# Patch embedding, selective-scan block and two gated MLPs, chunked in two

A Trainium2 kernel in raw Bass, and a series of changes to it. Each change is traced through the code, then its result is given.

The batch is cut into two chunks of T = 320 columns, and each chunk's scan is cut into 32 units of four states each. `schedule()` lists, per unit, the projection, norm and MLP steps that run beside the scan, and every engine walks that list, all but PE taking some of the steps one or two slots late. For each unit GpSimd fills a slot of `hs`, ScalarE writes the decays into `da`, the Vector engine scans and multiplies by C, which PE has broadcast into `cps`, and the states are summed by PE in chunk 0 and by the Vector engine in chunk 1. The MLP weights stream through `wraw` and are split into high and low halves in `ws`. Semaphore counts order all of it, with `bank_full` and `bank_free` guarding the PSUM banks in `work`.

## The inputs

The reference program's inputs, by name, type and shape:

~~~text
x: float32 [64, 750, 1]
L0_tok_W: float32 [512, 128]
L0_tok_b: float32 [512]
L0_attn_rms1_w: float32 [512]
L0_attn_in_proj_w: float32 [2688, 512]
L0_attn_dt_proj_w: float32 [1024, 128]
L0_attn_dt_proj_b: float32 [1024]
L0_attn_A_log: float32 [1024, 16]
L0_attn_D_skip: float32 [1024]
L0_attn_out_proj_w: float32 [512, 1024]
L0_attn_rms2_w: float32 [512]
L0_attn_gate_w: float32 [2048, 512]
L0_attn_up_w: float32 [2048, 512]
L0_attn_down_w: float32 [512, 2048]
L0_ffn_w_gate: float32 [2048, 512]
L0_ffn_w_up: float32 [2048, 512]
L0_ffn_w_down: float32 [512, 2048]
~~~

## The kernel

This version passes the check below.

~~~python
from contextlib import ExitStack
import concourse.bass as bass
from concourse import mybir
F32 = mybir.dt.float32
F32R = mybir.dt.float32r
ALU = mybir.AluOpType
ACT = mybir.ActivationFunctionType
P = 128
BATCH, SERIES = 64, 750
PATCH, HOP = 128, 64
STEPS = (SERIES // HOP) - 1
D = 512
DI = 1024
XB = 256
NS = 16
HID = 2048
EPS = 1e-5
NCH = 2
CB = BATCH // NCH
T = CB * STEPS
KD = D // P
KI = DI // P
HT = HID // P
NQ = 4
QU = NS // NQ
UNITS = KI * QU
BANK = 512
IN_DT, IN_X, IN_B, IN_CZ = 0, 1, 3, 5
IN_TILES = 5 + 2 * KI
IN_GROUPS = [(0, 5), (5, 9), (9, 13), (13, 17), (17, 21)]
S_TOKB, S_DTB, S_DSKIP, S_W1, S_W2 = 0, 4, 12, 20, 24
S_ALOG = 28
S_PICKX = S_ALOG + KI * NS
S_IDENT = S_PICKX + P
S_COLS = S_IDENT + P
NH, NB, ND, NC, NG = 3, 3, 2, 2, 4
HALVED = (1, 3)
WSLOT = 2 * D
DVE_SHARE = 6
NRAW, NW = 4, 3
HH = HT // 2
SPLITS = 4 * (HH + KD)
LOADS = KD + SPLITS
def a_steps(c):
    norm = [("tok", c), ("ln1_mean", c), ("ln1_var", c), ("rms1", c)]
    tiles = [[("dtp", c, m), ("xs", c, m), ("in_c", c, m), ("in_z", c, m)] for m in range(KI)]
    first = [("in_dt", c), ("in_b", c, 0), ("in_x", c, 0), ("in_b", c, 1), ("in_x", c, 1)]
    return norm, first, tiles
def m_steps(c):
    s = [("out", c, o) for o in range(KD)] + [("rms2", c)]
    for mlp in range(2):
        if mlp == 1:
            s += [("ln2_mean", c), ("ln2_var", c)]
        for half in range(2):
            s += [("gu", c, mlp, half, j) for j in range(HH)] + [("down", c, mlp, half, o) for o in range(KD)]
    return s
def schedule():
    norm0, first0, tiles0 = a_steps(0)
    norm1, first1, tiles1 = a_steps(1)
    dtp, xs, in_c, in_z = tiles0[0]
    slots = [(None, norm0 + first0[0:3] + [dtp, xs, in_c, in_z]), (None, first0[3:])]
    bg = [half for t in tiles0[1:] for half in (t[0::2], t[1::2])]
    bg += [norm1[0:2], norm1[2:3], norm1[3:4], first1]
    bg += [half for t in tiles1[:KI - 1] for half in (t[0::2], t[1::2])]
    assert len(bg) == UNITS
    slots += list(enumerate(bg))
    steps = m_steps(0)
    dtp, xs, in_c, in_z = tiles1[KI - 1]
    first = [[in_c, in_z] + steps[0:1], steps[1:2] + [dtp], steps[2:3], steps[3:4] + [xs], steps[4:5]]
    rest, left = steps[5:], UNITS - len(first)
    for u, bg in enumerate(first):
        slots.append((UNITS + u, bg))
    for u in range(left):
        slots.append((UNITS + len(first) + u, rest[len(rest) * u // left:len(rest) * (u + 1) // left]))
    slots.append((None, m_steps(1)))
    return slots
MIXFROM = 36
LATE = ("dtp", "xs", "in_c", "in_z", "out")
def late(slots, lag):
    def lag_of(i, s):
        return lag if i == 1 or (s[0] in LATE and slots[i][0] is not None) else 0
    return [(unit, [s for j in range(max(0, i - lag), i + 1) for s in slots[j][1] if lag_of(j, s) == i - j])
            for i, (unit, _) in enumerate(slots)]
def work_bank_uses():
    uses, counts, turn, banks = {}, [0] * NG, 0, NG - 1
    for unit, steps in schedule():
        if unit == UNITS:
            banks, turn = NG, NG - 1
        for s in steps:
            names = {"tok": [("tok", s[1], k) for k in range(KD)],
                     "gu": [(s, "gate"), (s, "up")]}.get(s[0], [s])
            for n in names:
                b = turn % banks
                uses[n] = (b, counts[b])
                counts[b] += 1
                turn += 1
    return uses
def build(nc, patches, tok_w, small, pick, w_in, w_dt, w_stream, out):
    slots = schedule()
    uses = work_bank_uses()
    silus = {s: i for i, s in enumerate(s for _, steps in slots for s in steps if s[0] in ("in_z", "gu"))}
    readers = [s for _, steps in slots for s in steps if s[0] in ("out", "gu", "down")]
    load_of = {s: i for i, s in enumerate(readers)}
    split_loads = [i for i, s in enumerate(readers) if s[0] != "out"]
    split_of = {readers[i]: k for k, i in enumerate(split_loads)}
    c_dram = nc.dram_tensor("c_rows", (NCH * KI, 2, P, T), F32, kind="Internal").ap()
    b_dram = nc.dram_tensor("b_rows", (NCH, XB, T), F32, kind="Internal").ap()
    with ExitStack() as ctx:
        def sb(name, shape, dtype=F32):
            return ctx.enter_context(nc.sbuf_tensor(name, shape, dtype))
        def sem(name):
            return ctx.enter_context(nc.semaphore(name))
        sm = sb("sm", [P, S_COLS])
        a_neg = sb("a_neg", [P, KI * NS])
        mean_w = sb("mean_w", [P, P])
        pick_c = sb("pick_c", [P, NQ * P], F32R)
        h = sb("h", [P, NCH, KD, T])
        a = sb("a", [P, NCH, KD, T])
        sq = sb("sq", [P, KD, T])
        xv = sq[:, 0:2, :]
        bs = sq[:, 2:4, :]
        rstd_ln = sb("rstd_ln", [P, T])
        rstd = sb("rstd", [P, T])
        dt = sb("dt", [P, KI, T])
        xf = sb("xf", [P, KI, T])
        z = sb("z", [P, KI, T])
        yg = sb("yg", [P, KI, T])
        c_part = sb("c_part", [P, 2, T], F32R)
        c_st = sb("c_st", [P, NC, 2, T], F32R)
        pair = sb("pair", [P, 2, T])
        sp_u, sp_l = pair[:, 0, :], pair[:, 1, :]
        gt = pair
        sp_e = sb("sp_e", [P, T])
        gs = sp_e
        th = sb("th", [P, 2, T])
        dtx = sb("dtx", [P, 2, T])
        bb = sb("bb", [P, NB, NQ * T])
        da = sb("da", [P, ND, NQ * T])
        hs = sb("hs", [P, NH, NQ, T])
        acc = sb("acc", [P, 2, T])
        ysum = sb("ysum", [P, T])
        eps_col = sb("eps_col", [P, 1])
        eps_ap = eps_col[:, :]
        with ExitStack() as prep:
            def sb_prep(name, shape):
                return prep.enter_context(nc.sbuf_tensor(name, shape, F32))
            pat = sb_prep("pat", [P, NCH, T])
            tokw = sb_prep("tokw", [P, D])
            win = sb_prep("win", [P, IN_TILES, D])
            wdt = sb_prep("wdt", [P, DI])
            hn = sb_prep("hn", [P, KD, T])
            dti = sb_prep("dti", [P, T])
            pick_in = sb_prep("pick_in", [P, NQ * P])
        wraw = sb("wraw", [P, NRAW, WSLOT])
        ws = sb("ws", [P, NW, 2, WSLOT], F32R)
        hn2 = sb("hn2", [P, 2, KD, T], F32R)
        gated = sb("gated", [P, 2, HH, T], F32R)
        work = [ctx.enter_context(nc.psum_tensor(f"work{i}", [P, BANK], F32)) for i in range(NG)]
        cps = [ctx.enter_context(nc.psum_tensor(f"c_bcast{i}", [P, 2, BANK], F32)) for i in range(2)]
        pat_loaded, tokw_loaded, small_loaded = sem("pat_loaded"), sem("tokw_loaded"), sem("small_loaded")
        win_loaded = [sem(f"win_loaded{g}") for g in range(len(IN_GROUPS))]
        wdt_loaded = sem("wdt_loaded")
        w_loaded = [sem(f"w_loaded{i}") for i in range(NRAW)]
        w_hi_done, w_lo_pool, w_lo_dve = sem("w_hi_done"), sem("w_lo_pool"), sem("w_lo_dve")
        c_hi_done, c_lo_done, c_stored = sem("c_hi_done"), sem("c_lo_done"), sem("c_stored")
        c_loaded = [sem(f"c_loaded{i}") for i in range(NC)]
        pick_loaded, pick_done = sem("pick_loaded"), sem("pick_done")
        hn2_hi, hn2_lo = sem("hn2_hi"), sem("hn2_lo")
        gated_raw, gated_hi, gated_lo = sem("gated_raw"), sem("gated_hi"), sem("gated_lo")
        bb_loaded = [sem(f"bb_loaded{i}") for i in range(NB)]
        b_stored = sem("b_stored")
        out_stored = sem("out_stored")
        consts_done = sem("consts_done")
        a_neg_exp = sem("a_neg_exp")
        a_neg_done = sem("a_neg_done")
        bank_full = [sem(f"bank_full{i}") for i in range(NG)]
        bank_free = [sem(f"bank_free{i}") for i in range(NG)]
        h_done = sem("h_done")
        centered = sem("centered")
        sq_done = sem("sq_done")
        ln_done = sem("ln_done")
        rstd_done = sem("rstd_done")
        norm_done = sem("norm_done")
        dti_done, xv_done, bs_done = sem("dti_done"), sem("xv_done"), sem("bs_done")
        sp_act = sem("sp_act")
        halved_done, h_summed, sum_done, sum_read = sem("halved_done"), sem("h_summed"), sem("sum_done"), sem("sum_read")
        sp_rest, sp_small = sem("sp_rest"), sem("sp_small")
        dt_ready, x_ready, z_ready = sem("dt_ready"), sem("x_ready"), sem("z_ready")
        th_done, th_used = sem("th_done"), sem("th_used")
        dtx_done, dbx_done, da_done, da_zeroed = sem("dtx_done"), sem("dbx_done"), sem("da_done"), sem("da_zeroed")
        scan_done, h_used, y_done = sem("scan_done"), sem("h_used"), sem("y_done")
        c_full, c_free = sem("c_full"), sem("c_free")
        res_done = sem("res_done")
        h1_done, final_done = sem("h1_done"), sem("final_done")
        dve_chain = sem("dve_chain")
        def bank(name):
            return work[uses[name][0]][:, 0:T]
        def full(eng, name):
            name = (name, "up") if name[0] == "gu" else name
            b, n = uses[name]
            eng.wait_ge(bank_full[b], n + 1)
        def free_of(name):
            return bank_free[uses[name][0]]
        def small_ap(col, i):
            return sm[:, col + i:col + i + 1]
        def norm_index(name, c):
            return [("ln1", 0), ("rms1", 0), ("ln1", 1), ("rms1", 1), ("rms2", 0), ("ln2", 0), ("rms2", 1),
                    ("ln2", 1)].index((name, c))
        def ln_index(name, c):
            return [("ln1", 0), ("ln1", 1), ("ln2", 0), ("ln2", 1)].index((name, c))
        def tile_of(s):
            return HH * (4 * s[1] + 2 * s[2] + s[3]) + s[4]
        def down_step(half, o):
            return ("down", half // 4, half // 2 % 2, half % 2, o)
        def mlp_norm(c, mlp):
            return 2 * c + mlp
        def on_dve(k):
            return k % DVE_SHARE == DVE_SHARE - 1
        def low_part(eng, k):
            n = len([i for i in range(k + 1) if on_dve(i) == on_dve(k)])
            eng.wait_ge(w_lo_dve if on_dve(k) else w_lo_pool, n)
        def splits_at(s):
            if s[0] == "out":
                return range(SPLITS * s[1], SPLITS * s[1] + NW - 1) if s[2] == KD - 1 else []
            if s in split_of and split_of[s] % SPLITS < SPLITS - NW + 1:
                return [split_of[s] + NW - 1]
            return []
        block = ctx.enter_context(nc.Block())
        @block.sync
        def _(sp):
            sp.dma_start(pat[:, :, :], patches).then_inc(pat_loaded, 16)
            sp.dma_start(tokw[:, :], tok_w).then_inc(tokw_loaded, 16)
            sp.dma_start(sm[:, :], small).then_inc(small_loaded, 16)
            sp.dma_start(pick_in[:, :], pick).then_inc(pick_loaded, 16)
            for g, (lo, hi) in enumerate(IN_GROUPS):
                sp.dma_start(win[:, lo:hi, :], w_in[:, lo:hi, :]).then_inc(win_loaded[g], 16)
                if g == 0:
                    sp.dma_start(wdt[:, :], w_dt).then_inc(wdt_loaded, 16)
            def load_b(u):
                c, m, q = u // UNITS, u % UNITS // QU, u % QU
                if u >= NB:
                    sp.wait_ge(dbx_done, u - NB + 1)
                if u % UNITS in (0, UNITS // 2):
                    sp.wait_ge(b_stored, 16 * (2 * c + 2 * m // KI + 1))
                rows = b_dram[c].rearrange("(g n) t -> g (n t)", n=NS)
                for g in range(2):
                    src = rows[2 * m + g:2 * m + g + 1, q * NQ * T:(q + 1) * NQ * T].to_broadcast([64, NQ * T])
                    sp.dma_start(bb[64 * g:64 * g + 64, u % NB, :], src).then_inc(bb_loaded[u % NB], 16)
            def load_c(t):
                sp.wait_ge(c_stored, 16 * (t + 1))
                if t >= NC:
                    sp.wait_ge(c_full, 2 * QU * (t - NC + 1))
                for odd in range(2):
                    for part in range(2):
                        src = c_dram[t, part].rearrange("(k o r) t -> o r k t", o=2, r=32)[odd]
                        lo = 64 * odd + 32 * part
                        sp.dma_start(c_st[lo:lo + 32, t % NC, :, :].bitcast(F32), src).then_inc(c_loaded[t % NC], 16)
            def load_w(i):
                if i >= len(readers):
                    return
                if i == 0:
                    full(sp, ("in_z", 1, 0))
                if i >= NRAW:
                    if readers[i - NRAW][0] == "out":
                        full(sp, readers[i - NRAW])
                    else:
                        low_part(sp, split_of[readers[i - NRAW]])
                sp.dma_start(wraw[:, i % NRAW, :], w_stream[i % LOADS]).then_inc(w_loaded[i % NRAW], 16)
            for unit, steps in late(slots, 1):
                if unit is not None and unit + NB - 1 < NCH * UNITS:
                    load_b(unit + NB - 1)
                for s in steps:
                    if s[0] == "in_b":
                        c, i = s[1:]
                        sp.wait_ge(bs_done, 2 * c + i + 1)
                        sp.dma_start(b_dram[c, i * P:(i + 1) * P, :], bs[:, i, :]).then_inc(b_stored, 16)
                        if c + i == 0:
                            for u in range(NB - 1):
                                load_b(u)
                    if s == ("in_c", 0, 0):
                        load_c(0)
                    if s == ("in_z", 1, 0):
                        for i in range(NRAW):
                            load_w(i)
                    if s in load_of and load_of[s] >= 1:
                        load_w(load_of[s] + NRAW - 1)
                if unit is not None and unit % QU == QU // 2 and unit // QU + 1 < NCH * KI:
                    load_c(unit // QU + 1)
            for c in range(NCH):
                for o in range(KD):
                    sp.wait_ge(final_done, KD * c + o + 1)
                    sp.dma_start(out[o * P:(o + 1) * P, c * T:(c + 1) * T], h[:, c, o, :]).then_inc(out_stored, 16)
            sp.wait_ge(out_stored, 16 * NCH * KD)
        @block.gpsimd
        def _(pool):
            nc.gpsimd.memset(da[:, :, :], 0.0).then_inc(da_zeroed, 1)
            def split_low(k):
                pool.wait_ge(w_hi_done, k + 1)
                nc.gpsimd.tensor_tensor(ws[:, k % NW, 1, :], wraw[:, split_loads[k] % NRAW, :],
                                        ws[:, k % NW, 0, :].bitcast(F32), ALU.subtract).then_inc(w_lo_pool, 1)
            def input_term(u):
                c, m, q = u // UNITS, u % UNITS // QU, u % QU
                t = c * KI + m
                if q == 0:
                    pool.wait_ge(dt_ready, t + 1)
                    pool.wait_ge(x_ready, t + 1)
                    if t >= 2:
                        pool.wait_ge(dbx_done, QU * (t - 1))
                    nc.gpsimd.tensor_tensor(dtx[:, t % 2, :], dt[:, m, :], xf[:, m, :], ALU.mult).then_inc(dtx_done, 1)
                    pool.wait_ge(dtx_done, t + 1)
                pool.wait_ge(bb_loaded[u % NB], 32 * (u // NB + 1))
                if u >= NH:
                    if u - NH < UNITS:
                        pool.wait_ge(h_summed, u - NH + 1)
                    else:
                        pool.wait_ge(h_used, u - NH - UNITS + 1)
                nc.gpsimd.tensor_tensor(hs[:, u % NH, :, :], dtx[:, t % 2, :].unsqueeze(1).to_broadcast([P, NQ, T]),
                                        bb[:, u % NB, :].rearrange("p (n t) -> p n t", t=T),
                                        ALU.mult).then_inc(dbx_done, 1)
            def softplus(c, m):
                i = KI * c + m
                pool.wait_ge(sp_rest, i + 1)
                nc.gpsimd.tensor_tensor(sp_u[:, :], sp_u[:, :], sp_l[:, :], ALU.add).then_inc(sp_small, 1)
                pool.wait_ge(sp_small, i + 1)
                nc.gpsimd.tensor_tensor(dt[:, m, :], dt[:, m, :], sp_u[:, :], ALU.add).then_inc(dt_ready, 1)
            for unit, steps in late(slots, 2):
                if unit is not None:
                    input_term(unit)
                for s in steps:
                    if s[0] == "dtp":
                        softplus(s[1], s[2])
                    for k in splits_at(s):
                        if not on_dve(k):
                            split_low(k)
        @block.scalar
        def _(act):
            tables = [""]
            def log_tables():
                if tables[0] != "log":
                    nc.scalar.preload_act_table_set("natural_log_exp_and_others")
                    tables[0] = "log"
            log_tables()
            act.wait_ge(small_loaded, 16)
            nc.scalar.activation(a_neg[:, :], sm[:, S_ALOG:S_ALOG + KI * NS], ACT.Exp).then_inc(a_neg_exp, 1)
            def decay(u):
                c, m, q = u // UNITS, u % UNITS // QU, u % QU
                if u == 0:
                    act.wait_ge(da_zeroed, 1)
                    act.wait_ge(a_neg_done, 1)
                act.wait_ge(dt_ready, c * KI + m + 1)
                if u >= ND:
                    act.wait_ge(scan_done, u - ND + 1)
                src = dt[:, m, :].rearrange("p (b t) -> p b t", t=STEPS)[:, :, 1:]
                for i in range(NQ):
                    dst = da[:, u % ND, i * T:(i + 1) * T].rearrange("p (b t) -> p b t", t=STEPS)[:, :, 1:]
                    n = m * NS + q * NQ + i
                    last = nc.scalar.activation(dst, src, ACT.Exp, scale=a_neg[:, n:n + 1])
                last.then_inc(da_done, 1)
            def split_high(k):
                i = split_loads[k]
                act.wait_ge(w_loaded[i % NRAW], 16 * (i // NRAW + 1))
                if k >= NW:
                    full(act, readers[split_loads[k - NW]])
                nc.scalar.copy(ws[:, k % NW, 0, :], wraw[:, i % NRAW, :]).then_inc(w_hi_done, 1)
            def hn2_high(c, mlp):
                n, v = mlp_norm(c, mlp), norm_index(("rms2", "ln2")[mlp], c)
                if n >= 1:
                    full(act, ("gu", (n - 1) // 2, (n - 1) % 2, 1, HH - 1))
                for k in range(KD):
                    act.wait_ge(norm_done, KD * v + k + 1)
                    nc.scalar.copy(hn2[:, 0, k, :], sq[:, k, :]).then_inc(hn2_hi, 1)
            def gated_high(n):
                act.wait_ge(gated_raw, n + 1)
                if n % HH == 0 and n >= HH:
                    full(act, down_step(n // HH - 1, KD - 1))
                nc.scalar.copy(gated[:, 0, n % HH, :], gt[:, n % 2, :]).then_inc(gated_hi, 1)
            def squares(x, v, written, count):
                log_tables()
                stored = {2: 2, 4: 4}.get(v, 0)
                if stored:
                    act.wait_ge(b_stored, 16 * stored)
                for k in range(KD):
                    act.wait_ge(written, KD * count + k + 1)
                    nc.scalar.activation(sq[:, k, :], x[:, k, :], ACT.Square).then_inc(sq_done, 1)
            def inverse_root(name, v):
                full(act, name)
                nc.scalar.activation(rstd_ln[:, :], bank(name), ACT.Ln, bias=eps_ap).then_inc(free_of(name), 1)
                act.wait_ge(free_of(name), uses[name][1] + 1)
                if v >= 1:
                    act.wait_ge(norm_done, KD * v)
                nc.scalar.activation(rstd[:, :], rstd_ln[:, :], ACT.Exp, scale=-0.5).then_inc(rstd_done, 1)
            def step(s):
                kind, c = s[0], s[1]
                if kind == "tok":
                    for k in range(KD):
                        full(act, ("tok", c, k))
                        nc.scalar.activation(h[:, c, k, :], bank(("tok", c, k)), ACT.Identity,
                                             bias=small_ap(S_TOKB, k)).then_inc(free_of(("tok", c, k)), 1)
                        act.wait_ge(free_of(("tok", c, k)), uses[("tok", c, k)][1] + 1)
                        act.sem_inc(h_done, 1)
                elif kind == "ln1_var":
                    squares(a[:, c, :, :], norm_index("ln1", c), centered, ln_index("ln1", c))
                    inverse_root(s, norm_index("ln1", c))
                elif kind == "rms1":
                    squares(a[:, c, :, :], norm_index("rms1", c), norm_done, norm_index("ln1", c))
                    inverse_root(s, norm_index("rms1", c))
                elif kind == "rms2":
                    squares(a[:, c, :, :], norm_index("rms2", c), res_done, c)
                    inverse_root(s, norm_index("rms2", c))
                    hn2_high(c, 0)
                elif kind == "ln2_var":
                    squares(a[:, c, :, :], norm_index("ln2", c), centered, ln_index("ln2", c))
                    inverse_root(s, norm_index("ln2", c))
                    hn2_high(c, 1)
                elif kind == "in_c":
                    t = KI * c + s[2]
                    if t >= 1:
                        act.wait_ge(c_stored, 16 * t)
                    full(act, s)
                    nc.scalar.copy(c_part[:, 0, :], bank(s)).then_inc(c_hi_done, 1)
                elif kind in ("in_dt", "in_x", "in_b", "xs"):
                    dst, done = {"in_dt": lambda: (dti[:, :], dti_done), "in_x": lambda: (xv[:, s[2], :], xv_done),
                                 "in_b": lambda: (bs[:, s[2], :], bs_done), "xs": lambda: (xf[:, s[2], :], x_ready)}[kind]()
                    if kind == "xs" and c >= 1:
                        act.wait_ge(y_done, KI * (c - 1) + s[2] + 1)
                    full(act, s)
                    nc.scalar.copy(dst, bank(s)).then_inc(done, 1)
                    act.wait_ge(done, {"in_dt": c + 1, "in_x": 2 * c + s[-1] + 1, "in_b": 2 * c + s[-1] + 1}.get(
                        kind, KI * c + s[-1] + 1))
                    act.sem_inc(free_of(s), 1)
                elif kind == "in_z":
                    silu(s, s)
                elif kind == "dtp":
                    m = s[2]
                    i = KI * c + m
                    if c >= 1:
                        act.wait_ge(y_done, KI * (c - 1) + m + 1)
                    log_tables()
                    if i >= 1:
                        act.wait_ge(dt_ready, i)
                    full(act, s)
                    nc.scalar.activation(dt[:, m, :], bank(s), ACT.Relu, bias=small_ap(S_DTB, m))
                    nc.scalar.activation(sp_u[:, :], bank(s), ACT.Abs, bias=small_ap(S_DTB, m)).then_inc(free_of(s), 1)
                    act.wait_ge(free_of(s), uses[s][1] + 1)
                    nc.scalar.activation(sp_u[:, :], sp_u[:, :], ACT.Exp, scale=-1.0).then_inc(sp_act, 1)
                    act.wait_ge(sp_act, 2 * i + 1)
                    nc.scalar.activation(sp_l[:, :], sp_u[:, :], ACT.Ln, bias=1.0).then_inc(sp_act, 1)
                elif kind == "gu":
                    silu(s, (s, "gate"))
                    n, j = tile_of(s), s[4]
                    if j >= 1:
                        gated_high(n - 1)
                    if j == HH - 1:
                        gated_high(n)
            def silu(s, name):
                i = silus[s]
                full(act, name)
                if i >= 2:
                    act.wait_ge(th_used, i - 1)
                tables[0] = "tanh"
                nc.scalar.activation(th[:, i % 2, :], bank(name), ACT.Tanh, scale=0.5).then_inc(th_done, 1)
            def store_c(t):
                act.wait_ge(c_lo_done, t + 1)
                act.dma_start(c_dram[t].rearrange("i p t -> p i t"), c_part[:, :, :].bitcast(F32)).then_inc(c_stored, 16)
            act_slots = late(slots, 1)
            for i, (unit, steps) in enumerate(act_slots):
                if unit == 0:
                    decay(0)
                if unit is not None and unit + 1 < NCH * UNITS:
                    decay(unit + 1)
                for s in act_slots[i - 1][1] if i else []:
                    if s[0] == "in_c":
                        store_c(KI * s[1] + s[2])
                for s in steps:
                    for k in splits_at(s):
                        split_high(k)
                    step(s)
        @block.vector
        def _(dve):
            chain = [0]
            def link(ins):
                chain[0] += 1
                ins.then_inc(dve_chain, 1)
                dve.wait_ge(dve_chain, chain[0])
            nc.vector.memset(eps_ap, EPS)
            nc.vector.memset(mean_w[:, :], 1.0 / D).then_inc(consts_done, 1)
            dve.wait_ge(pick_loaded, 16)
            nc.vector.tensor_copy(pick_c[:, :], pick_in[:, :]).then_inc(pick_done, 1)
            dve.wait_ge(a_neg_exp, 1)
            nc.vector.tensor_scalar(a_neg[:, :], a_neg[:, :], -1.0, None, ALU.mult).then_inc(a_neg_done, 1)
            def scan(u):
                flat = hs[:, u % NH, :, :].rearrange("p n t -> p (n t)")
                dve.wait_ge(dbx_done, u + 1)
                dve.wait_ge(da_done, u + 1)
                nc.vector.tensor_tensor_scan(flat, da[:, u % ND, :], flat, 0.0, ALU.mult, ALU.add).then_inc(scan_done, 1)
            def times_c(u):
                dve.wait_ge(scan_done, u + 1)
                for half in range(2):
                    pair = hs[:, u % NH, 2 * half:2 * half + 2, :]
                    dve.wait_ge(c_full, 2 * u + half + 1)
                    nc.vector.tensor_tensor(pair, pair, cps[half][:, :, 0:T], ALU.mult).then_inc(c_free, 1)
            def add_states(u):
                c, m, q = u // UNITS, u % UNITS // QU, u % QU
                slot = hs[:, u % NH, :, :]
                dve.wait_ge(c_free, 2 * u + 2)
                if c == 0:
                    if q in HALVED:
                        nc.vector.tensor_tensor(slot[:, 0:2, :], slot[:, 0:2, :], slot[:, 2:4, :],
                                                ALU.add).then_inc(halved_done, 1)
                elif q == 0:
                    nc.vector.tensor_tensor(acc[:, :, :], slot[:, 0:2, :], slot[:, 2:4, :], ALU.add).then_inc(h_used, 1)
                else:
                    link(nc.vector.tensor_tensor(acc[:, :, :], acc[:, :, :], slot[:, 0:2, :], ALU.add))
                    nc.vector.tensor_tensor(acc[:, :, :], acc[:, :, :], slot[:, 2:4, :], ALU.add).then_inc(h_used, 1)
                if c == 1:
                    dve.wait_ge(h_used, u - UNITS + 1)
                    if q == QU - 1:
                        link(nc.vector.tensor_tensor(ysum[:, :], acc[:, 0, :], acc[:, 1, :], ALU.add))
                        if m == KI - 1:
                            gate_y(c, m, ysum[:, :])
            def gate_y(c, m, total):
                t = KI * c + m
                dve.wait_ge(x_ready, t + 1)
                if c == 0:
                    dve.wait_ge(sum_done, t + 1)
                nc.vector.scalar_tensor_tensor(out=ysum[:, :], in0=xf[:, m, :], scalar=small_ap(S_DSKIP, m),
                                               in1=total, op0=ALU.mult, op1=ALU.add).then_inc(sum_read, 1)
                dve.wait_ge(sum_read, t + 1)
                dve.wait_ge(z_ready, t + 1)
                if c >= 1:
                    full(dve, ("out", c - 1, KD - 1))
                nc.vector.scalar_tensor_tensor(out=yg[:, m, :], in0=ysum[:, :], scalar=0.5, in1=z[:, m, :],
                                               op0=ALU.mult, op1=ALU.mult).then_inc(y_done, 1)
            def center(name, src, dst, done):
                full(dve, name)
                for k in range(KD):
                    nc.vector.tensor_tensor(dst[:, k, :], src[:, k, :], bank(name), ALU.subtract).then_inc(centered, 1)
                dve.wait_ge(centered, KD * done)
                dve.sem_inc(free_of(name), 1)
            def silu2(s, name, dst, done):
                i = silus[s]
                dve.wait_ge(th_done, i + 1)
                return nc.vector.scalar_tensor_tensor(out=dst, in0=th[:, i % 2, :], scalar=1.0, in1=bank(name),
                                                      op0=ALU.add, op1=ALU.mult)
            def step(s):
                kind, c = s[0], s[1]
                if kind == "ln1_mean":
                    center(s, h[:, c, :, :], a[:, c, :, :], ln_index("ln1", c) + 1)
                elif kind == "ln2_mean":
                    dve.wait_ge(h1_done, KD * (c + 1))
                    center(s, h[:, c, :, :], a[:, c, :, :], ln_index("ln2", c) + 1)
                elif kind in ("ln1_var", "ln2_var"):
                    name = kind[0:3]
                    dst = a[:, c, :, :] if name == "ln1" else sq[:, :, :]
                    dve.wait_ge(rstd_done, norm_index(name, c) + 1)
                    for k in range(KD):
                        nc.vector.tensor_tensor(dst[:, k, :], a[:, c, k, :], rstd[:, :], ALU.mult).then_inc(norm_done, 1)
                    if name == "ln2":
                        hn2_low(c, 1)
                elif kind in ("rms1", "rms2"):
                    dve.wait_ge(rstd_done, norm_index(kind, c) + 1)
                    if (kind, c) == ("rms1", 1):
                        full(dve, ("in_z", 0, KI - 1))
                    dst, w = (hn, S_W1) if kind == "rms1" else (sq, S_W2)
                    for k in range(KD):
                        nc.vector.scalar_tensor_tensor(out=dst[:, k, :], in0=a[:, c, k, :], scalar=small_ap(w, k),
                                                       in1=rstd[:, :], op0=ALU.mult, op1=ALU.mult).then_inc(norm_done, 1)
                    if kind == "rms2":
                        hn2_low(c, 0)
                elif kind == "in_c":
                    t = KI * c + s[2]
                    dve.wait_ge(c_hi_done, t + 1)
                    nc.vector.tensor_tensor(c_part[:, 1, :], bank(s), c_part[:, 0, :].bitcast(F32),
                                            ALU.subtract).then_inc(c_lo_done, 1)
                    dve.wait_ge(c_lo_done, t + 1)
                    dve.sem_inc(free_of(s), 1)
                elif kind == "in_z":
                    if c >= 1:
                        dve.wait_ge(y_done, KI * (c - 1) + s[2] + 1)
                    silu2(s, s, z[:, s[2], :], None).then_inc(z_ready, 1)
                    dve.wait_ge(z_ready, KI * c + s[2] + 1)
                    dve.sem_inc(free_of(s), 1)
                    dve.sem_inc(th_used, 1)
                elif kind == "dtp":
                    i = KI * c + s[2]
                    dve.wait_ge(sp_act, 2 * i + 2)
                    link(nc.vector.tensor_scalar(sp_e[:, :], sp_u[:, :], 1.0, -1.0, ALU.add, ALU.add))
                    nc.vector.tensor_tensor(sp_u[:, :], sp_u[:, :], sp_e[:, :], ALU.subtract).then_inc(sp_rest, 1)
                elif kind == "out":
                    full(dve, s)
                    nc.vector.tensor_tensor(a[:, c, s[2], :], a[:, c, s[2], :], bank(s), ALU.add).then_inc(res_done, 1)
                    dve.wait_ge(res_done, KD * c + s[2] + 1)
                    dve.sem_inc(free_of(s), 1)
                elif kind == "gu":
                    n, j = tile_of(s), s[4]
                    if n == 0:
                        dve.wait_ge(dt_ready, NCH * KI)
                    link(silu2(s, (s, "gate"), gs[:, :], None))
                    dve.sem_inc(free_of((s, "gate")), 1)
                    dve.sem_inc(th_used, 1)
                    full(dve, s)
                    if n >= 2:
                        dve.wait_ge(gated_lo, n - 1)
                    nc.vector.scalar_tensor_tensor(out=gt[:, n % 2, :], in0=gs[:, :], scalar=0.5, in1=bank((s, "up")),
                                                   op0=ALU.mult, op1=ALU.mult).then_inc(gated_raw, 1)
                    if j >= 1:
                        gated_low(n - 1)
                    dve.wait_ge(gated_raw, n + 1)
                    dve.sem_inc(free_of((s, "up")), 1)
                    if j == HH - 1:
                        gated_low(n)
                elif kind == "down":
                    mlp, half, o = s[2], s[3], s[4]
                    full(dve, s)
                    into = a if mlp == 0 else h
                    ins = nc.vector.tensor_tensor(into[:, c, o, :], into[:, c, o, :], bank(s), ALU.add)
                    if (mlp, half) == (1, 1):
                        ins.then_inc(final_done, 1)
                        dve.wait_ge(final_done, KD * c + o + 1)
                    else:
                        link(ins)
                    dve.sem_inc(free_of(s), 1)
                    if (mlp, half) == (0, 1):
                        nc.vector.tensor_tensor(h[:, c, o, :], h[:, c, o, :], a[:, c, o, :], ALU.add).then_inc(h1_done, 1)
            def split_low(k):
                dve.wait_ge(w_hi_done, k + 1)
                nc.vector.tensor_tensor(ws[:, k % NW, 1, :], wraw[:, split_loads[k] % NRAW, :],
                                        ws[:, k % NW, 0, :].bitcast(F32), ALU.subtract).then_inc(w_lo_dve, 1)
            def gated_low(n):
                dve.wait_ge(gated_hi, n + 1)
                nc.vector.tensor_tensor(gated[:, 1, n % HH, :], gt[:, n % 2, :], gated[:, 0, n % HH, :].bitcast(F32),
                                        ALU.subtract).then_inc(gated_lo, 1)
            def hn2_low(c, mlp):
                n = mlp_norm(c, mlp)
                for k in range(KD):
                    dve.wait_ge(hn2_hi, KD * n + k + 1)
                    nc.vector.tensor_tensor(hn2[:, 1, k, :], sq[:, k, :], hn2[:, 0, k, :].bitcast(F32),
                                            ALU.subtract).then_inc(hn2_lo, 1)
            for unit, steps in late(slots, 1):
                pieces = []
                if unit is not None:
                    pieces = [lambda u=unit: scan(u), lambda u=unit: times_c(u), lambda u=unit: add_states(u)]
                    if unit % QU == 0 and 0 < unit <= UNITS:
                        pieces.append(lambda m=unit // QU - 1: gate_y(0, m, work[NG - 1][:, 0:T]))
                    if unit % QU == 0 and unit > UNITS:
                        pieces.insert(2, lambda m=unit // QU - KI - 1: gate_y(1, m, ysum[:, :]))
                todo = []
                for s in steps:
                    todo.append(lambda s=s: step(s))
                    todo += [lambda k=k: split_low(k) for k in splits_at(s) if on_dve(k)]
                mix = pieces + todo
                if unit is not None and unit >= MIXFROM:
                    mix = sum(([p] + todo[i:i + 1] for i, p in enumerate(pieces)), []) + todo[len(pieces):]
                for f in mix:
                    f()
        @block.tensor
        def _(pe):
            def product(name, pairs):
                b, n = uses[name]
                if n >= 1:
                    pe.wait_ge(bank_free[b], n)
                elif b == NG - 1:
                    pe.wait_ge(sum_read, KI)
                for k, (w, x, *ready) in enumerate(pairs):
                    if ready:
                        pe.wait_ge(*ready)
                    last = nc.tensor.matmul(work[b][:, 0:T], w, x, start=(k == 0), stop=(k == len(pairs) - 1))
                last.then_inc(bank_full[b], 1)
            def c_broadcast(u):
                c, m, q = u // UNITS, u % UNITS // QU, u % QU
                t = KI * c + m
                if u == 0:
                    pe.wait_ge(pick_done, 1)
                pe.wait_ge(c_loaded[t % NC], 64 * (t // NC + 1))
                for half in range(2):
                    if u >= 1:
                        pe.wait_ge(c_free, 2 * (u - 1) + half + 1)
                    for i in range(2):
                        lo = (2 * half + i) * P
                        rows = slice(64 * (q % 2), 64 * (q % 2) + 64)
                        last = nc.tensor.matmul(cps[half][:, i, 0:T], pick_c[rows, lo:lo + P],
                                                c_st[rows, t % NC, q // 2, :], start=True, stop=True)
                    last.then_inc(c_full, 1)
            def state_sum(u):
                m, q = u // QU, u % QU
                if q == 0 and m >= 1:
                    pe.wait_ge(sum_read, m)
                if q in HALVED:
                    pe.wait_ge(halved_done, len(HALVED) * m + HALVED.index(q) + 1)
                else:
                    pe.wait_ge(c_free, 2 * u + 2)
                states = NQ // 2 if q in HALVED else NQ
                for i in range(states):
                    last = nc.tensor.matmul(work[NG - 1][:, 0:T], sm[:, S_IDENT:S_IDENT + P], hs[:, u % NH, i, :],
                                            start=(q == 0 and i == 0), stop=(q == QU - 1 and i == states - 1))
                    if i < states - 1:
                        continue
                    last.then_inc(h_summed, 1)
                if q == QU - 1:
                    pe.wait_ge(h_summed, u + 1)
                    pe.sem_inc(sum_done, 1)
            def split_products(w, x, *ready):
                return [(w[i], x[j], *ready) for i, j in ((0, 0), (0, 1), (1, 0))]
            def split_weights(s, i):
                return [ws[:, split_of[s] % NW, part, i * P:(i + 1) * P] for part in range(2)]
            def step(s):
                kind, c = s[0], s[1]
                if kind == "tok":
                    if c == 0:
                        pe.wait_ge(pat_loaded, 16)
                        pe.wait_ge(tokw_loaded, 16)
                    for k in range(KD):
                        product(("tok", c, k), [(tokw[:, k * P:(k + 1) * P], pat[:, c, :])])
                elif kind in ("ln1_mean", "ln2_mean"):
                    if kind == "ln1_mean":
                        pe.wait_ge(consts_done, 1)
                    written = h_done if kind == "ln1_mean" else h1_done
                    product(s, [(mean_w[:, :], h[:, c, k, :], written, KD * c + k + 1) for k in range(KD)])
                elif kind in ("ln1_var", "ln2_var", "rms1", "rms2"):
                    v = norm_index(kind[0:3] if kind[0] == "l" else kind, c)
                    product(s, [(mean_w[:, :], sq[:, k, :], sq_done, KD * v + k + 1) for k in range(KD)])
                elif kind in ("in_dt", "in_x", "in_b", "in_c", "in_z"):
                    t = {"in_dt": IN_DT, "in_x": IN_X + s[-1], "in_b": IN_B + s[-1], "in_c": IN_CZ + 2 * s[-1],
                         "in_z": IN_CZ + 2 * s[-1] + 1}[kind]
                    v = norm_index("rms1", c)
                    if c == 0:
                        for g, (lo, hi) in enumerate(IN_GROUPS):
                            if lo == t:
                                pe.wait_ge(win_loaded[g], 16)
                    product(s, [(win[:, t, k * P:(k + 1) * P], hn[:, k, :], norm_done, KD * v + k + 1) for k in range(KD)])
                elif kind == "dtp":
                    if c == 0 and s[2] == 0:
                        pe.wait_ge(wdt_loaded, 16)
                    pe.wait_ge(dti_done, c + 1)
                    product(s, [(wdt[:, s[2] * P:(s[2] + 1) * P], dti[:, :])])
                elif kind == "xs":
                    m = s[2]
                    if c == 0 and m == 0:
                        pe.wait_ge(small_loaded, 16)
                    pe.wait_ge(xv_done, 2 * c + m // 4 + 1)
                    rows = slice(32 * (m % 4), 32 * (m % 4) + 32)
                    product(s, [(sm[rows, S_PICKX:S_PICKX + P], xv[rows, m // 4, :])])
                elif kind == "out":
                    i = load_of[s]
                    pe.wait_ge(w_loaded[i % NRAW], 16 * (i // NRAW + 1))
                    product(s, [(wraw[:, i % NRAW, m * P:(m + 1) * P], yg[:, m, :], y_done, KI * c + m + 1)
                                for m in range(KI)])
                elif kind == "gu":
                    n = mlp_norm(c, s[2])
                    low_part(pe, split_of[s])
                    for i, part in enumerate(("gate", "up")):
                        product((s, part), [p for k in range(KD) for p in
                                            split_products(
                                                split_weights(s, KD * i + k), [hn2[:, j, k, :] for j in range(2)],
                                                hn2_lo, KD * n + k + 1)])
                elif kind == "down":
                    done = HH * (4 * c + 2 * s[2] + s[3])
                    low_part(pe, split_of[s])
                    product(s, [p for k in range(HH) for p in
                                split_products(split_weights(s, k), [gated[:, j, k, :] for j in range(2)], gated_lo, done + k + 1)])
            for unit, steps in slots:
                if unit is not None:
                    c_broadcast(unit)
                    if 0 < unit <= UNITS:
                        state_sum(unit - 1)
                for s in steps:
                    step(s)
def kernel(**inputs):
    import numpy as np
    import concourse.bacc as bacc
    from concourse.bass_utils import run_bass_kernel_spmd
    g = {k: np.asarray(v) for k, v in inputs.items()}
    f = np.float32
    def cols(v, n):
        return v.reshape(n, P).T
    x = g["x"][:, :, 0]
    starts = [i * HOP for i in range(STEPS)]
    assert starts[-1] + PATCH <= SERIES < starts[-1] + HOP + PATCH
    pat = np.stack([x[:, s:s + PATCH] for s in starts], 1).reshape(BATCH * STEPS, PATCH).T
    pat = pat.reshape(P, NCH, T)
    wi = g["L0_attn_in_proj_w"]
    z0, x0, b0, c0, d0 = 0, DI, DI + XB, DI + 2 * XB, 2 * DI + 2 * XB
    starts = [d0, x0, x0 + P, b0, b0 + P]
    for m in range(KI):
        starts += [c0 + m * P, z0 + m * P]
    by_state = np.arange(P).reshape(P // NS, NS).T.ravel()
    order = {s: (s + by_state if c0 <= s < c0 + DI else s + np.arange(P)) for s in starts}
    w_in = np.stack([wi[order[s]].T.reshape(KD, P, P).transpose(1, 0, 2).reshape(P, D) for s in starts], 1)
    row, ch = np.arange(P)[:, None] % 32, np.arange(P)[None, :]
    pick_x = (row == 16 * (ch // 64) + ch % 16).astype(f)
    pick_c = np.concatenate([row == (P // NS) * i + ch // 16 for i in range(NQ)], 1).astype(f)
    small = np.concatenate([
        cols(g["L0_tok_b"], KD), cols(g["L0_attn_dt_proj_b"], KI), cols(g["L0_attn_D_skip"], KI),
        cols(g["L0_attn_rms1_w"], KD), cols(g["L0_attn_rms2_w"], KD),
        g["L0_attn_A_log"].reshape(KI, P, NS).transpose(1, 0, 2).reshape(P, KI * NS), pick_x, np.eye(P, dtype=f)], 1)
    def mlp(gate, up, down):
        gt = gate.T.reshape(KD, P, HT, P).transpose(2, 1, 0, 3).reshape(HT, P, D)
        ut = up.T.reshape(KD, P, HT, P).transpose(2, 1, 0, 3).reshape(HT, P, D)
        gu = np.concatenate([gt, ut], 2)
        dn = down.reshape(KD, P, 2, HH, P).transpose(2, 0, 4, 3, 1).reshape(2, KD, P, WSLOT)
        return [gu[:HH], dn[0], gu[HH:], dn[1]]
    wo = g["L0_attn_out_proj_w"].reshape(KD, P, KI, P).transpose(0, 3, 2, 1).reshape(KD, P, WSLOT)
    w_stream = np.concatenate([wo] + mlp(g["L0_attn_gate_w"], g["L0_attn_up_w"], g["L0_attn_down_w"])
                           + mlp(g["L0_ffn_w_gate"], g["L0_ffn_w_up"], g["L0_ffn_w_down"]), 0)
    arrays = {
        "patches": pat, "tok_w": g["L0_tok_W"].T, "small": small, "pick": pick_c, "w_in": w_in, "w_dt": g["L0_attn_dt_proj_w"].T,
        "w_stream": w_stream}
    arrays = {k: np.ascontiguousarray(v) for k, v in arrays.items()}
    nc = bacc.Bacc("TRN2", target_bir_lowering=False, num_devices=1)
    aps = [nc.dram_tensor(k, v.shape, mybir.dt.from_np(v.dtype), kind="ExternalInput").ap() for k, v in arrays.items()]
    out = nc.dram_tensor("out", (D, BATCH * STEPS), F32, kind="ExternalOutput").ap()
    build(nc, *aps, out)
    r = run_bass_kernel_spmd(nc, [arrays], core_ids=[0])
    return np.ascontiguousarray(r.results[0]["out"].T).reshape(BATCH, STEPS, D)
~~~

## The check

Each version is built for the chip and then run in the instruction-level simulator with its race detector on. The run must end, and the outputs must be finite and agree with the reference within bounds. A version can fail by a data race (a PSUM bank conflict among them), a semaphore race, a deadlock, NaN or inf, wrong values, a read of memory that it has not written, or a refusal by the build. The simulator fills memory that was never written with NaN and refuses most reads of bytes that still belong to an earlier tile.

## Change 1, to the kernel above

~~~diff
--- before.py
+++ after.py
@@ -33,7 +33,7 @@
 S_PICKX = S_ALOG + KI * NS
 S_IDENT = S_PICKX + P
 S_COLS = S_IDENT + P
-NH, NB, ND, NC, NG = 3, 3, 2, 2, 4
+NH, NB, ND, NC, NG = 4, 3, 2, 2, 4
 HALVED = (1, 3)
 WSLOT = 2 * D
 DVE_SHARE = 6
@@ -650,7 +650,7 @@
                     todo += [lambda k=k: split_low(k) for k in splits_at(s) if on_dve(k)]
                 mix = pieces + todo
                 if unit is not None and unit >= MIXFROM:
-                    mix = sum(([p] + todo[i:i + 1] for i, p in enumerate(pieces)), []) + todo[len(pieces):]
+                    mix = pieces[:2] + todo[:1] + pieces[2:] + todo[1:]
                 for f in mix:
                     f()
         @block.tensor
~~~

The change gives `hs` four slots instead of three and, from unit `MIXFROM` on, has the Vector engine run `scan` and `times_c` back to back, then one step, then the remaining pieces. Two things are to be checked: whether the larger `hs` still fits in SBUF beside `wraw`, `ws`, `hn2` and `gated`, and whether no step placed before `add_states` waits on work that needs its `h_used`.

With `NH` at 4, `hs` takes 20,480 bytes per partition, and the buffers up to `eps_col` come to 140,404. `prep` closes before `wraw` is allocated, so `wraw` (16,384), `ws` (24,576), `hn2` (10,240) and `gated` (20,480) stand where the 60,160 bytes of `prep` stood. The sum is 212,084. The Trainium skill's page on SBUF leaves about 208 KiB, 212,992 bytes, beside the descriptor scratch, so all of them fit.

Outside the Vector engine `h_used` is awaited by `pool.wait_ge(h_used, u - NH - UNITS + 1)`, which for unit u names `add_states(u - 4)`. The step now ahead of `add_states(u)` waits for PE and ScalarE work, and that work reaches GpSimd through `split_low` and `dbx_done` of slots up to u. It therefore needs `add_states(u - 4)`, four slots back in the Vector program. `times_c(u)` waits for `c_broadcast(u)`, which PE issues before any step of slot u, and PE's earlier steps need Vector steps of earlier slots alone. No wait points forward.

Verdict: it passes the check.

Result: the version passed the check.

## Change 2, to the kernel above

~~~diff
--- before.py
+++ after.py
@@ -33,8 +33,9 @@
 S_PICKX = S_ALOG + KI * NS
 S_IDENT = S_PICKX + P
 S_COLS = S_IDENT + P
-NH, NB, ND, NC, NG = 3, 3, 2, 2, 4
-HALVED = (1, 3)
+NH, NB, ND, NC, NG = 4, 3, 2, 2, 4
+HALVED = (1,)
+HALVED_POOL = 2
 WSLOT = 2 * D
 DVE_SHARE = 6
 NRAW, NW = 4, 3
@@ -183,6 +184,7 @@
         norm_done = sem("norm_done")
         dti_done, xv_done, bs_done = sem("dti_done"), sem("xv_done"), sem("bs_done")
         sp_act = sem("sp_act")
+        halved_pool = sem("halved_pool")
         halved_done, h_summed, sum_done, sum_read = sem("halved_done"), sem("h_summed"), sem("sum_done"), sem("sum_read")
         sp_rest, sp_small = sem("sp_rest"), sem("sp_small")
         dt_ready, x_ready, z_ready = sem("dt_ready"), sem("x_ready"), sem("z_ready")
@@ -323,9 +325,16 @@
                 nc.gpsimd.tensor_tensor(sp_u[:, :], sp_u[:, :], sp_l[:, :], ALU.add).then_inc(sp_small, 1)
                 pool.wait_ge(sp_small, i + 1)
                 nc.gpsimd.tensor_tensor(dt[:, m, :], dt[:, m, :], sp_u[:, :], ALU.add).then_inc(dt_ready, 1)
+            def halve(u):
+                slot = hs[:, u % NH, :, :]
+                pool.wait_ge(c_free, 2 * u + 2)
+                nc.gpsimd.tensor_tensor(slot[:, 0:2, :], slot[:, 0:2, :], slot[:, 2:4, :],
+                                        ALU.add).then_inc(halved_pool, 1)
             for unit, steps in late(slots, 2):
                 if unit is not None:
                     input_term(unit)
+                    if unit < UNITS and unit % QU == HALVED_POOL + 1:
+                        halve(unit - 1)
                 for s in steps:
                     if s[0] == "dtp":
                         softplus(s[1], s[2])
@@ -687,9 +696,11 @@
                     pe.wait_ge(sum_read, m)
                 if q in HALVED:
                     pe.wait_ge(halved_done, len(HALVED) * m + HALVED.index(q) + 1)
+                elif q == HALVED_POOL:
+                    pe.wait_ge(halved_pool, m + 1)
                 else:
                     pe.wait_ge(c_free, 2 * u + 2)
-                states = NQ // 2 if q in HALVED else NQ
+                states = NQ // 2 if q in HALVED or q == HALVED_POOL else NQ
                 for i in range(states):
                     last = nc.tensor.matmul(work[NG - 1][:, 0:T], sm[:, S_IDENT:S_IDENT + P], hs[:, u % NH, i, :],
                                             start=(q == 0 and i == 0), stop=(q == QU - 1 and i == states - 1))
@@ -761,10 +772,13 @@
             for unit, steps in slots:
                 if unit is not None:
                     c_broadcast(unit)
-                    if 0 < unit <= UNITS:
+                    pooled = (unit - 1) % QU == HALVED_POOL
+                    if 0 < unit <= UNITS and not pooled:
                         state_sum(unit - 1)
                 for s in steps:
                     step(s)
+                if unit is not None and 0 < unit <= UNITS and pooled:
+                    state_sum(unit - 1)
 def kernel(**inputs):
     import numpy as np
     import concourse.bacc as bacc
~~~

The change gives `hs` four slots and, in the first chunk, moves one halving to GpSimd's `halve` and leaves one on the Vector engine, with the matching `state_sum` issued after the slot's steps. Two things are to be checked: whether `halved_pool` and `h_summed` order every access to the halved `hs` slot, and whether the PE steps now ahead of `state_sum` can finish without its `h_summed`.

Take unit u of chunk 0 with u % 4 = 2. `scan(u)` waits for `dbx_done` from `input_term(u)`, and `times_c(u)` brings `c_free` to 2u + 2, the count `halve(u)` awaits. `add_states` with `HALVED = (1,)` leaves this quarter alone. `halve` runs once per group, so `halved_pool` reaches m + 1 exactly when group m is halved, and `pe.wait_ge(halved_pool, m + 1)` precedes the reads of two states. They raise `h_summed` to u + 1, the count `input_term(u + 4)` awaits before it refills the slot. Every access is ordered.

The moved call falls in units 3, 7, ..., 31, whose steps are `xs` and `in_z`, or `ln1_var` in unit 15. They use banks 0 to 2, while `state_sum` owns `work[NG - 1]`. Their banks and operands come from ScalarE and Vector work that needs `scan` and `times_c` up to unit - 1. `h_summed` gates `input_term(unit)` only for `state_sum(unit - 4)`, and `sum_done` reaches them through `y_done` of groups closed earlier. The steps finish and `state_sum` follows.

Verdict: it passes the check.

Result: the version passed the check.

## Change 3, on top of change 2

~~~diff
--- before.py
+++ after.py
@@ -34,7 +34,7 @@
 S_IDENT = S_PICKX + P
 S_COLS = S_IDENT + P
 NH, NB, ND, NC, NG = 4, 3, 2, 2, 4
-HALVED = (1,)
+HALVED = (1, 3)
 HALVED_POOL = 2
 WSLOT = 2 * D
 DVE_SHARE = 6
@@ -696,11 +696,9 @@
                     pe.wait_ge(sum_read, m)
                 if q in HALVED:
                     pe.wait_ge(halved_done, len(HALVED) * m + HALVED.index(q) + 1)
-                elif q == HALVED_POOL:
-                    pe.wait_ge(halved_pool, m + 1)
                 else:
                     pe.wait_ge(c_free, 2 * u + 2)
-                states = NQ // 2 if q in HALVED or q == HALVED_POOL else NQ
+                states = NQ // 2 if q in HALVED else NQ
                 for i in range(states):
                     last = nc.tensor.matmul(work[NG - 1][:, 0:T], sm[:, S_IDENT:S_IDENT + P], hs[:, u % NH, i, :],
                                             start=(q == 0 and i == 0), stop=(q == QU - 1 and i == states - 1))
~~~

The change adds quarter 3 to `HALVED` and removes `HALVED_POOL` from `state_sum`, which then waits on `c_free` and sums four states for quarter 2. Two things are to be checked: whether the `hs` slot that `state_sum` reads for quarter 2 is ordered against every writer of it, and whether the `halved_done` counts awaited match the increments of `add_states`.

In GpSimd's loop `halve(unit - 1)` is still called for every chunk-0 unit with `unit % QU == HALVED_POOL + 1`, so for unit 2 it adds states 2 and 3 into states 0 and 1 of `hs` slot 2, once `c_free` has reached 6. In `state_sum(2)` the quarter now falls into the `else` branch, `pe.wait_ge(c_free, 2 * u + 2)`, which is also 6. That count comes from `times_c(2)`, which stands behind `input_term(2)` through `dbx_done` but says nothing of `halve(2)`. The one wait on `halved_pool` went with this diff. PE therefore reads `hs[:, 2, 0, :]` while GpSimd may be writing it: a data race in the first group.

The other counts agree: `add_states` halves quarters 1 and 3, two per group, and `state_sum` awaits 2m + 1 and 2m + 2.

There is a second fault. Four states are summed for quarter 2, so a finished `halve` makes states 2 and 3 count twice. That shows only when outputs are compared, after the unordered read has been met.

Verdict: it fails with a data race.

Result: the version failed with a data race.

~~~text
RaceCondition: Single-core race (core 0)
READ(hs) without proper synchronization with prior op WRITE(hs) which is Pool instruction #16, but this READ is only synchronized with Pool instructions through #14.
Prior Instruction I-603 :  PL TensorTensor wait:S[c_free]>=6 out=[dt.float32@hs_set+2560:[[5120, 128], [1, 640]]] in=[dt.float32@hs_set+2560:[[5120, 128], [1, 640]], dt.float32@hs_set+3200:[[5120, 128], [1, 640]]] op=AluOpType.add  update:S[halved_pool]++1
Current Instruction I-4956 :  PE Matmult wait:S[c_free]>=6 out=[dt.float32@work3_set:[[512, 128], [1, 320]]] in=[dt.float32@hs_set+2560:[[5120, 128], [1, 320]], dt.float32@sm_set+284:[[412, 128], [1, 128]]] start_tensor_calc=False stop_tensor_calc=False tile_size=(128, 128) tile_position=(0, 0) 
~~~

## Change 4, on top of change 1

~~~diff
--- before.py
+++ after.py
@@ -759,11 +759,13 @@
                     product(s, [p for k in range(HH) for p in
                                 split_products(split_weights(s, k), [gated[:, j, k, :] for j in range(2)], gated_lo, done + k + 1)])
             for unit, steps in slots:
-                if unit is not None:
+                if unit is not None and unit <= UNITS + 4:
                     c_broadcast(unit)
                     if 0 < unit <= UNITS:
                         state_sum(unit - 1)
-                for s in steps:
+                for j, s in enumerate(steps):
+                    if j == len(steps) - 1 and unit is not None and UNITS + 4 <= unit < 2 * UNITS - 1:
+                        c_broadcast(unit + 1)
                     step(s)
 def kernel(**inputs):
     import numpy as np
~~~

The change makes the PE issue `c_broadcast` for each unit after `UNITS + 4` one slot earlier, just before that slot's last step. Two things are to be checked: whether every slot concerned holds a step, so that each `c_broadcast` is issued once and in order, and whether `times_c(unit)` can raise the awaited `c_free` without the PE step that now follows.

Slot 36 holds `rms2`, and slots 37 to 63 share the 50 steps of `rest` by `len(rest) * u // left` with `left` = 27, so each holds one or two. The index `len(steps) - 1` is met once per slot. Slot 36 issues `c_broadcast(36)` at its head and 37 before `rms2`; slots 37 to 62 issue 38 to 63; slot 63 fails `unit < 2 * UNITS - 1`. Each broadcast is issued once, in ascending order. The sync engine issues `load_c(t)` in slot 4t - 2, ahead of slot 4t - 1 where PE now first wants it.

`c_broadcast(unit + 1)` waits for `c_free` up to 2·unit + 2, raised by `times_c(unit)`. The Vector order is `pieces[:2]`, `scan` and `times_c`, before any step of the slot. `scan(unit)` needs `decay(unit)` from ScalarE's previous slot and `input_term(unit)` from the head of GpSimd's slot; `times_c(unit)` needs `c_broadcast(unit)`, issued one slot earlier, or for unit 36 at the head of its own slot. All of these rest on steps of earlier slots, already issued by PE, so the step held behind the broadcast is not needed.

Verdict: it passes the check.

Result: the version passed the check.

## Change 5, on top of change 1

~~~diff
--- before.py
+++ after.py
@@ -324,9 +324,10 @@
                 pool.wait_ge(sp_small, i + 1)
                 nc.gpsimd.tensor_tensor(dt[:, m, :], dt[:, m, :], sp_u[:, :], ALU.add).then_inc(dt_ready, 1)
             for unit, steps in late(slots, 2):
-                if unit is not None:
-                    input_term(unit)
-                for s in steps:
+                first = 1 if unit is not None and unit > UNITS + 4 else 0
+                for i, s in enumerate(steps):
+                    if i == first and unit is not None:
+                        input_term(unit)
                     if s[0] == "dtp":
                         softplus(s[1], s[2])
                     for k in splits_at(s):
@@ -472,9 +473,9 @@
                     if s[0] == "in_c":
                         store_c(KI * s[1] + s[2])
                 for s in steps:
+                    step(s)
                     for k in splits_at(s):
                         split_high(k)
-                    step(s)
         @block.vector
         def _(dve):
             chain = [0]
@@ -650,7 +651,7 @@
                     todo += [lambda k=k: split_low(k) for k in splits_at(s) if on_dve(k)]
                 mix = pieces + todo
                 if unit is not None and unit >= MIXFROM:
-                    mix = pieces[:2] + todo[:1] + pieces[2:] + todo[1:]
+                    mix = sum(([p] + todo[i:i + 1] for i, p in enumerate(pieces)), []) + todo[len(pieces):]
                 for f in mix:
                     f()
         @block.tensor
~~~

The change moves GpSimd's `input_term` inside the loop over a slot's steps, puts ScalarE's `split_high` after `step`, and restores the alternating Vector order. Two things are to be checked: whether ScalarE's `step(s)` can finish without the `split_high` calls now behind it, and whether every unit's list from `late(slots, 2)` reaches index `first`, so that `input_term` runs once per unit.

On ScalarE, the `gu` step for split k needs PE's product k and so the high half k, issued with step k - 2. Alone that holds. Unit 41 begins with the `gu` of k = 7, j = 7, whose `gated_high(n)` waits for `gated_raw` from the Vector engine. That stands behind `scan(41)`, which waits for `input_term(41)`; with `first` = 1 GpSimd calls it after `split_low(9)`, which waits for `split_high(9)`, now behind the same ScalarE step. That is a circle.

An earlier fault lies in the list lengths. Unit 0 is slot index 2. `late(slots, 2)` moves its `dtp` and `in_c` to index 4 and the steps of index 1 to index 3, so unit 0's list is empty and the loop never calls `input_term(0)`, the call with q = 0 that writes `dtx[:, 0, :]`. Unit 1 has a list, and `input_term(1)`, with q = 1, skips that write, waits for `bb_loaded[1]` and reads `dtx[:, 0, :]`. Nothing has been written there, and unit 1 comes long before unit 41.

Verdict: it reads memory that it has not written, or goes out of bounds.

Result: the version read memory that it had not written, or went out of bounds.

~~~text
RuntimeError: Attempt to read data for sbuf tensor dtx (id: 24) accessed memory that's uninitialized
~~~

## Change 6, to the kernel above

~~~diff
--- before.py
+++ after.py
@@ -33,11 +33,11 @@
 S_PICKX = S_ALOG + KI * NS
 S_IDENT = S_PICKX + P
 S_COLS = S_IDENT + P
-NH, NB, ND, NC, NG = 3, 3, 2, 2, 4
+NH, NB, ND, NC, NG = 3, 4, 2, 2, 4
 HALVED = (1, 3)
 WSLOT = 2 * D
 DVE_SHARE = 6
-NRAW, NW = 4, 3
+NRAW, NW = 3, 4
 HH = HT // 2
 SPLITS = 4 * (HH + KD)
 LOADS = KD + SPLITS
~~~

The change gives `bb` four slots, cuts `wraw` from four slots to three, and raises `ws` from three slots to four. Two things are to be checked: whether the loads that `load_w` issues let `split_high` run as far ahead as `splits_at` now asks without a circular wait, and whether the resized `bb`, `wraw` and `ws` fit in SBUF together with the other buffers.

With `NW` at 4 the step of split k asks for split k + 3, while reader i brings load i + 2 under `NRAW` = 3. Unit 49 ends with the `down` of k = 23, reader 27, which wants split 26 and so load 30. Unit 50 holds `ln2_mean` alone, and load 30 belongs to reader 28 in unit 51. There the sync engine first runs `load_b(54)`, waiting for `dbx_done` at 51, from `input_term(50)`. GpSimd reaches that after `split_low(26)`, which waits for `split_high(26)`, which waits for load 30. The wait is circular.

That would stop a run, but `build` allocates first. `bb` grows by 5,120 bytes, so the buffers through `eps_col` take 140,404. `wraw` at 12,288, `ws` at 32,768 and `hn2` at 10,240 bring the sum to 195,700, and `gated`, 2·8·320 words of four bytes, would end at 216,180. The Trainium skill's SBUF page leaves about 208 KiB, 212,992 bytes. `gated`, the last SBUF buffer, has no room, and the kernel is not built.

Verdict: the build refuses it.

Result: the version was refused by the build.

~~~text
AssertionError: ran out of SBUF while allocating tensor gated (dt.float32r[128, 2, 8, 320]); need 20480B, have 17088B (base=212256, top=229344)
  line 812, in kernel: build(nc, *aps, out)
  line 157, in build: gated = sb("gated", [P, 2, HH, T], F32R)
  line 110, in sb: return ctx.enter_context(nc.sbuf_tensor(name, shape, dtype))
~~~
